# A change to a kernel

A Trainium2 kernel in raw Bass. Each change is traced through the code before it is run; then its result is given, and at the end why.

## The inputs

The reference program's inputs, by name, type and shape:

~~~text
L0_attn_Z_in: float32 [4, 256, 256]
L0_attn_A_l: float32 [32, 32]
L0_attn_r_l: float32 [1]
L0_attn_B_l: float32 [32, 32]
L0_attn_C_l: float32 [32, 32]
L0_ffn_rn_pre1: float32 [256]
L0_ffn_rn_pre2: float32 [256]
L0_ffn_rn_post1: float32 [256]
L0_ffn_rn_post2: float32 [256]
L0_ffn_rn_post: float32 [256]
L0_ffn_w_gate: float32 [256, 1024]
L0_ffn_w_up: float32 [256, 1024]
L0_ffn_w_down: float32 [1024, 256]
L0_ffn_router_w: float32 [256, 8]
L0_ffn_router_scale: float32 [256]
L0_ffn_per_expert_scale: float32 [8]
L0_ffn_we_gate: float32 [8, 256, 128]
L0_ffn_we_up: float32 [8, 256, 128]
L0_ffn_we_down: float32 [8, 128, 256]
L1_attn_w_dkv: float32 [128, 256]
L1_attn_w_q: float32 [256, 256]
L1_attn_w_uk: float32 [256, 128]
L1_attn_w_uv: float32 [256, 128]
L1_attn_w_o: float32 [256, 256]
L1_ffn_wg: float32 [256, 8]
L1_ffn_w1: float32 [8, 128, 256]
L1_ffn_w2: float32 [8, 256, 128]
~~~

## The kernel

This version passes the check below. Parts that the changes do not touch are left out, as marked.

~~~python
from collections import namedtuple
from contextlib import ExitStack
import concourse.bass as bass
from concourse import mybir
F32 = mybir.dt.float32
F32R = mybir.dt.float32r
U32 = mybir.dt.uint32
ALU = mybir.AluOpType
ACT = mybir.ActivationFunctionType
AX = mybir.AxisListType
P = 128
D = 256
TOKENS = 1024
TILES = TOKENS // P
BT = 4
BLK = BT * P
KC = D // P
E = 8
J0 = 8
U0 = J0 + E
U1 = E
LN_EPS = 1e-5
RMS_EPS = 1e-6
ROOT = float(D) ** -0.5
SA = 32
HEADS = 16
HD = D // HEADS
SLOT = 32
SEQ = 256
LAG = 2
STAGES = ["ffn0", "attn0", "ffn0", "ffn1", "attn1", "ffn1"]
WA = 2 * D + 2 * P + D + D + 2 * D
W_Q, W_C, W_K, W_V, W_O = 0, 2 * D, 3 * D, 4 * D, 5 * D
ROWS = 3 * HD
STEP = 64
Stage = namedtuple("Stage", "s kind p k before after d0 d1")
FAR = 3.0e38
NA = 3
N_SETUP = 6
def program(nc, x_in, w0, w1, wr, pre, posts, att0, r0, ident_in, cap_in, iota_in, wa, sel_in, bias_in, out,
            stages=STAGES):
    with ExitStack() as ctx:
        def sb(name, shape, dt=F32):
            return ctx.enter_context(nc.sbuf_tensor(name, shape, dt))
        def sem(name):
            return ctx.enter_context(nc.semaphore(name))
        ps = ctx.enter_context(nc.psum_tensor("ps", [P, 8, 512], F32))
# ... lines 48 to 53 left out
        NST = 2
# ... lines 55 to 61 left out
        ident = sb("ident", [P, P])
# ... lines 63 to 68 left out
        macc = sb("macc", [P, BT, D])
# ... lines 70 to 104 left out
        with ExitStack() as first:
            def sb0(name, shape, dt=F32R):
                return first.enter_context(nc.sbuf_tensor(name, shape, dt))
# ... lines 108 to 110 left out
            w0d_l = sb0("w0d_l", [P, U0, D])
        wa_h = sb("wa_h", [P, WA], F32R)
        wa_l = sb("wa_l", [P, WA], F32R)
        sel = sb("sel", [P, 4, 4, P], F32R)
        bias = sb("bias", [P, 3 * P])
        ch = sb("ch", [P, BLK], F32R)
        cl = sb("cl", [P, BLK], F32R)
        qh = sb("qh", [P, 2, BLK], F32R)
        ql = sb("ql", [P, 2, BLK], F32R)
        kh, kl = ah, al
        qs = sb("qs", [P, HEADS // 2, BLK], F32R)
        ks = sb("ks", [P, HEADS // 2, BLK], F32R)
        va = sb("va", [P, BT, HEADS, SLOT])
        pb = sb("pb", [P, 4, 3 * P])
        pbt = sb("pbt", [P, 2, 4, 3 * P])
        wa_raw = va[:, :, :, :].rearrange("p t h s -> p (t h s)")[:, 0:WA]
        sel_raw = pbt[:, :, :, :].rearrange("p g j q -> p (g j q)")[:, 0:16 * P]
        ot = [b[:, :, :].rearrange("p s (g q) -> p (s g) q", q=SEQ) for b in (gel, act32)]
        on = comb[:, 0:2, :]
        oth = sb("oth", [P, 2, KC, P], F32R)
        otl = sb("otl", [P, 2, KC, P], F32R)
        mark = sb("mark", [P, 1])
        nmin = sb("nmin", [P, 4, 2])
        rec = sb("rec", [P, 2, HEADS])
        x_in_s = [sem(f"x_loaded{b}") for b in range(2)]
        ident_s = sem("ident_loaded")
# ... lines 137 to 210 left out
        sta_s = sem("stack_by_act")
        std_s = sem("stack_by_dve")
        s_ps = sem("scores_in_psum")
        sm_s = sem("scores_biased")
        exp_s = sem("probs_ready")
        t_ps = sem("probs_t_in_psum")
        ptd_s = sem("probs_t_by_dve")
        pta_s = sem("probs_t_by_act")
        pv_ps = sem("pv_in_psum")
        ot_s = sem("out_t_ready")
        ob_ps = sem("out_back_in_psum")
# ... lines 222 to 224 left out
        oth_s = sem("out_hi")
        otl_s = sem("out_lo")
        y_ps = sem("attn1_out_in_psum")
        yt_s = sem("attn1_tile_added")
        block = ctx.enter_context(nc.Block())
        plan, blocks = [], {"ffn0": 0, "ffn1": 0, "attn0": 0, "attn1": 0}
        for s, kind in enumerate(stages):
# ... lines 232 to 237 left out
        for st in plan:
# ... lines 239 to 241 left out
        def zt_count(p):
            return sum(1 for st in plan if st.kind != "attn0" for b in range(2) if st.p + b <= p)
        def units(st, b, kind):
            return {"ffn0": U0, "ffn1": U1}[kind] * ({"ffn0": st.d0, "ffn1": st.d1}[kind] + b * (st.kind == kind))
        def before(st, b):
            return st.kind if b else st.before
        blocks_before_attn1 = [st.d1 for st in plan if st.kind == "attn1"][0] if "attn1" in stages else 0
        def prepare_at(st, b):
            return 5 if b == 0 else 4
        last_ffn0 = max(st.s for st in plan if st.kind == "ffn0")
        WL = 4
        TK = 11
        by_act = (1, 3)
        def copied(hd):
            mine = [j for j in range(4) if (j in by_act) == (hd % 4 in by_act)]
            return pta_s if hd % 4 in by_act else ptd_s, len(mine) * (hd // 4) + mine.index(hd % 4) + 1
        def pv_bank(g):
            return 2 if g % 8 == 7 else 5
        def score_bank(hd):
            return hd % (2 * HEADS) % 3
        def turn_bank(hd):
            return (3, 4, 6)[hd % 3]
        def out_bank(n, t):
            return 5 if t and n % 2 else 7
        @block.sync
        def _(sp):
            def load_x(b):
                sp.dma_start(x[:, BT * b:BT * (b + 1), :],
                             x_in[BLK * b:BLK * (b + 1), :].rearrange("(t p) d -> p t d", p=P)).then_inc(x_in_s[b], 16)
            load_x(0)
            for u in range(U0 + U1):
                if u >= NST:
                    sp.wait_ge(w_lo, u - NST + 1)
                src, n = (w0[u], 3 * D) if u < U0 else (w1[u - U0], 2 * D)
                sp.dma_start(stage[:, u % NST, 0:n], src).then_inc(stage_s[u % NST], 16)
                if u == NST - 1:
                    load_x(1)
            if "attn1" in stages:
                for b in range(2):
                    sp.wait_ge(x_s[b], last_ffn0 + 1)
                sp.dma_start(wa_raw, wa).then_inc(wa_s, 16)
                sp.dma_start(sel_raw, sel_in.rearrange("p a b c -> p (a b c)")).then_inc(sel_in_s, 16)
                sp.dma_start(bias[:, :], bias_in).then_inc(sel_in_s, 16)
            for b in range(2):
                sp.wait_ge(x_s[b], len(stages))
                sp.dma_start(out[BLK * b:BLK * (b + 1), :].rearrange("(t p) d -> p t d", p=P),
                             x[:, BT * b:BT * (b + 1), :]).then_inc(out_s, 16)
            sp.wait_ge(out_s, 32)
        @block.gpsimd
        def _(pool):
# ... lines 292 to 296 left out
            def ln_scale(p):
                if p >= norms:
                    return
                kind = stages[p // 2]
                if kind == "ffn0":
                    mul, add = 1.0 + RMS_EPS, RMS_EPS * LN_EPS
                else:
                    mul, add = 1.0, LN_EPS
                pool.wait_ge(mv_s, p + 1)
                if p:
                    pool.wait_ge(zs_s, p)
                nc.gpsimd.tensor_scalar(zs_e[:, :], mv[:, :, 1], mul, add, ALU.mult, ALU.add).then_inc(zse_s, 1)
                pool.wait_ge(zse_s, p + 1)
                if p:
                    pool.wait_ge(z_s, p)
                nc.gpsimd.tensor_tensor(zs[:, :], zs_e[:, :], half[:, :], ALU.pow).then_inc(zs_s, 1)
            def rms(i, squares, ready, fb, mul, add):
                pool.wait_ge(squares, fb + 1)
                nc.gpsimd.tensor_scalar(ssq_e[:, i, :], ssq[:, i, :], mul, add, ALU.mult, ALU.add).then_inc(rms_e_s, 1)
                state["rms"] += 1
                pool.wait_ge(rms_e_s, state["rms"])
                nc.gpsimd.tensor_tensor(rinv[:, i, :], ssq_e[:, i, :], half[:, :], ALU.pow).then_inc(ready, 1)
            def split_squares(fb, count):
                for k, st in enumerate(st for st in plan if st.kind == "attn0"):
                    if fb == st.d0 - 1:
                        pool.wait_ge(vsq_s, 2 * k + count)
            def moe_rms(fb):
                split_squares(fb, 1)
                rms(1, msq_s, rm_s, fb, 1.0 / D, RMS_EPS)
            def sum_rms(fb):
                split_squares(fb, 2)
                rms(2, csq_s, rc_s, fb, 4.0 / D, 4.0 * RMS_EPS)
            def hidden_lo(st, b):
                for c in range(U1):
                    n = U1 * (st.k + b) + c
                    slot = (U0 * f0 + n) % NA
                    pool.wait_ge(ah1_s, n + 1)
                    if n >= NA:
                        pool.wait_ge(down1_s, n - NA + 1)
                    nc.gpsimd.tensor_tensor(al[:, slot, :], act32[:, n % 2, :], ah[:, slot, :].bitcast(F32),
                                            ALU.subtract).then_inc(al1_s, 1)
                    if before(st, b) == "ffn0" and c == 1:
                        moe_rms(f0 - 1)
                        pool.wait_ge(mn_s, f0)
                        nc.gpsimd.tensor_tensor(comb[:, :, :], comb[:, :, :], tmp[:, :, :], ALU.add).then_inc(comb_s, 1)
                    if before(st, b) == "ffn0" and c == 4:
                        sum_rms(f0 - 1)
                    if c == prepare_at(st, b):
                        ln_scale(st.p + b + 1)
                    if st.k + b == 1 and c >= U1 - WL and "attn1" in stages:
                        i = c - (U1 - WL)
                        cols = slice(i * WA // WL, (i + 1) * WA // WL)
                        if i == 0:
                            pool.wait_ge(wah_s, 1)
                        nc.gpsimd.tensor_tensor(wa_l[:, cols], wa_raw[:, cols], wa_h[:, cols].bitcast(F32),
                                                ALU.subtract).then_inc(wal_s, 1)
            ln_scale(0)
            for st in plan:
                for b in range(2):
                    if st.kind == "ffn1":
                        hidden_lo(st, b)
                    else:
                        ln_scale(st.p + b + 1)
                    if st.kind == "ffn0":
                        rms(0, dsq_s, rd_s, st.k + b, 1.0 / D, RMS_EPS)
                    if st.kind == "ffn0" and not (b and st.after == "ffn1"):
                        moe_rms(st.k + b)
                        sum_rms(st.k + b)
                if st.kind == "ffn1" and st.k == 0 and "attn1" in stages:
                    pool.wait_ge(wal_s, WL)
                    nc.gpsimd.memset(va[:, :, :, :], 0.0).then_inc(wal_s, 1)
                    pool.wait_ge(wal_s, WL + 1)
                    nc.gpsimd.memset(va[:, :, :, HD:HD + 1], 1.0).then_inc(wal_s, 1)
        @block.tensor
        def _(pe):
            def split3(o, lh, ll, rh, rl, start, stop, **kw):
                pe.matmul(o, lh, rh, start=start, stop=False, **kw)
                pe.matmul(o, ll, rh, start=False, stop=False, **kw)
                return pe.matmul(o, lh, rl, start=False, stop=stop, **kw)
            def transposes(p):
                pe.wait_ge(z_s, p + 1)
                if p == 0:
                    pe.wait_ge(ident_s, 16)
                for kc in range(KC):
                    for t in range(BT):
                        mm = pe.transpose(ps[:, kc, t * P:(t + 1) * P], z2[:, p % 2, t, kc * P:(kc + 1) * P],
                                          ident[:, :])
                mm.then_inc(zt_s, 1)
            def logits_t(which, bank, first):
                if first:
                    pe.wait_ge(wr_split, 1)
                for kc in range(KC):
                    mm = split3(ps[:, bank, :], wr_h[:, which, kc, :], wr_l[:, which, kc, :],
                                zh[:, kc, :], zl[:, kc, :], kc == 0, kc == KC - 1)
                mm.then_inc(lgt_ps_s, 1)
            def logits(bank, n):
                pe.wait_ge(lgt_s, n + 1)
                for t in range(BT):
                    mm = pe.transpose(ps[:, bank, t * E:(t + 1) * E], lgt[:, t * P:(t + 1) * P], ident[0:E, 0:E])
                mm.then_inc(lg_ps_s, 1)
            def left_downs(st, b):
                if before(st, b) == "ffn0":
                    for i in (LAG, 1):
                        down0(units(st, b, "ffn0") - i)
                if before(st, b) == "ffn1":
                    for i in (LAG, 1):
                        down1(units(st, b, "ffn1") - i)
# ... lines 404 to 411 left out
            def split_ready(p):
                pe.wait_ge(zh_s, zt_count(p))
                pe.wait_ge(zl_s, zt_count(p))
# ... lines 415 to 513 left out
            def attn1(st):
                p = st.p
                for b in range(2):
# ... lines 517 to 551 left out
                    for s in range(4, HEADS):
                        stack(b, s)
                        if s == 11:
                            pe.wait_ge(sta_s, 8 * b + 5)
                            pe.wait_ge(v_s, b + 1)
                            scores(2 * HEADS * b)
                    for hb in range(2 * HEADS):
                        hd = 2 * HEADS * b + hb
                        if hb == 0:
                            continue
                        if hb < HEADS:
                            s = HEADS // 2 + hb // 2
                            pe.wait_ge(std_s if s % 2 else sta_s, 8 * b + s // 2 + 1)
                        if hb < 3:
                            pe.wait_ge((sta_s, std_s)[hb - 1], 8 * b + 7)
                        scores(hd)
                        if hb == 2:
                            pe.wait_ge(sta_s, 8 * (b + 1))
                            pe.wait_ge(std_s, 8 * (b + 1))
                            pe.wait_ge(v_s, b + 1)
                        if hb >= 3:
                            probs_turn(hd - 3)
                        if hb % 4 in (1, 2) and hb >= 8:
                            pv(hd // 4 - 2, hb % 4 - 1)
                        for i, (at, step) in enumerate(zip((7, 9, 12, 14), 2 * (out_back, out_turn, out_project))):
                            if hb == HEADS + at:
                                step(2 * b, i // 3)
                    probs_turn(2 * HEADS * (b + 1) - 3)
                    out_turn(2 * b, 1)
                    probs_turn(2 * HEADS * (b + 1) - 2)
                    for c in range(2):
                        pv(8 * (b + 1) - 2, c)
                    probs_turn(2 * HEADS * (b + 1) - 1)
                    if b == 0 or st.after:
                        transposes(p + b + 1)
                    out_project(2 * b, 1)
                    for c in range(2):
                        pv(8 * (b + 1) - 1, c)
                if st.after != "ffn1":
                    for step in (out_back, out_turn, out_project):
                        step(3, 0)
                        step(3, 1)
            def stack(b, s):
                half, i = divmod(s, HEADS // 2)
                m, pair = divmod(i, 4)
                if half == 0:
                    pe.wait_ge(qh_s, 2 * b + m + 1)
                    pe.wait_ge(ql_s, 2 * b + m + 1)
                else:
                    pe.wait_ge(kh_s, 2 * b + m + 1)
                    pe.wait_ge(kl_s, 2 * b + m + 1)
                if s == 2:
                    pe.wait_ge(ql_s, 2 * b + 2)
                if s == 3 and b == 0:
                    pe.wait_ge(acc_s, E * f0 + U1 * blocks_before_attn1)
                if s >= 4:
                    done = (HEADS * b + s - 4) // 2 + 1
                    pe.wait_ge(std_s if s % 2 else sta_s, done)
                hi, lo = (qh, ql) if half == 0 else (kh, kl)
                pe.matmul(ps[:, 1 + s % 4, :], sel[:, 2 * half, pair, :], hi[:, m, :], start=True, stop=False)
                pe.matmul(ps[:, 1 + s % 4, :], sel[:, 2 * half + 1, pair, :], lo[:, m, :], start=False, stop=True)\
                  .then_inc(st_ps, 1)
            def scores(hd):
                t0, h = (hd // HEADS % 2) * SEQ, hd % HEADS
                r0, r1 = STEP * (h % 2), STEP * (h % 2) + ROWS
                if hd >= 3:
                    pe.wait_ge(exp_s, hd - 2)
                pe.matmul(ps[:, score_bank(hd), 0:P], qs[r0:r1, h // 2, t0:t0 + P], ks[r0:r1, h // 2, t0:t0 + P],
                          start=True, stop=True)
                pe.matmul(ps[:, score_bank(hd), P:3 * P], qs[r0:r1, h // 2, t0 + P:t0 + 2 * P],
                          ks[r0:r1, h // 2, t0:t0 + 2 * P], start=True, stop=True).then_inc(s_ps, 1)
            def probs_turn(hd):
                pe.wait_ge(exp_s, hd + 1)
                if hd >= 3:
                    pe.wait_ge(*copied(hd - 3))
                for c in range(3):
                    mm = pe.transpose(ps[:, turn_bank(hd), c * P:(c + 1) * P], pb[:, hd % 4, c * P:(c + 1) * P],
                                      ident[:, :])
                mm.then_inc(t_ps, 1)
            def pv(g, c):
                n, gi = divmod(g, 4)
                if c == 0:
                    for j in (2, 3):
                        pe.wait_ge(*copied(4 * g + j))
                    if g and pv_bank(g) == 5:
                        pe.wait_ge(ot_s, g)
                for j in range(4):
                    o = ps[SLOT * j:SLOT * (j + 1), pv_bank(g), g % 2 * SEQ + c * P:(g % 2 + 1) * SEQ]
                    mm = pe.matmul(o, va[:, 2 * (n % 2) + c, 4 * gi + j, :],
                                   pbt[:, g % 2, j, c * SEQ:SEQ + c * P], start=c == 0, stop=c == 1,
                                   skip_group_check=True, tile_position=(0, SLOT * j))
                if c == 1:
                    mm.then_inc(pv_ps, 1)
            def out_back(n, t):
                pe.wait_ge(ot_s, 4 * (n + 1))
                if n:
# ... lines 648 to 656 left out
            def out_turn(n, t):
                pe.wait_ge(on_s, 2 * n + t + 1)
                for kc in range(KC):
                    mm = pe.transpose(ps[:, out_bank(n, t), kc * P:(kc + 1) * P], on[:, t, kc * P:(kc + 1) * P],
                                      ident[:, :])
                mm.then_inc(o2_ps, 1)
            def out_project(n, t):
                pe.wait_ge(oth_s, 2 * n + t + 1)
                pe.wait_ge(otl_s, 2 * n + t + 1)
                for kc in range(KC):
                    w = W_O + kc * D
                    mm = split3(ps[:, out_bank(n, t), 0:D], oth[:, t, kc, :], otl[:, t, kc, :],
                                wa_h[:, w:w + D], wa_l[:, w:w + D], kc == 0, kc == KC - 1)
                mm.then_inc(y_ps, 1)
# ... lines 671 to 720 left out
        def _(act):
# ... lines 722 to 733 left out
            def z_hi(p):
                act.wait_ge(zt_s, zt_count(p))
                for kc in range(KC):
                    a = nc.scalar.activation(zh[:, kc, :], ps[:, kc, :], ACT.Copy)
                a.then_inc(zh_s, 1)
# ... lines 739 to 745 left out
            def logits_t_out(n, bank):
                act.wait_ge(lgt_ps_s, n + 1)
                nc.scalar.activation(lgt, ps[0:E, bank, :], ACT.Copy).then_inc(lgt_s, 1)
            def exps(n):
                act.wait_ge(lsh_s, n + 1)
                nc.scalar.activation(lex[:, :, :], lsh[:, :, :], ACT.Exp).then_inc(lex_s, 1)
            def gelu(n):
                act.wait_ge(gu_s, n + 1)
                if n >= 2:
                    act.wait_ge(prod_s, n - 1)
                nc.scalar.activation(gel[:, n % 2, :], ps[:, 2 * (n % 2), :], ACT.Gelu_apprx_tanh).then_inc(gelu_s, 1)
            def act_hi(n):
                act.wait_ge(prod_s, n + 1)
                if n >= NA:
                    act.wait_ge(down_s, n - NA + 1)
                nc.scalar.activation(ah[:, n % NA, :], act32[:, n % 2, :], ACT.Copy).then_inc(ah_s, 1)
            def moe_squares(fb, tiles=BT):
                squares(1, lambda t: macc[:, t, :], (acc_s, E * (fb + 1)), (dsq_s, fb + 1), msq_s, tiles)
            def sum_squares(fb, tiles=BT):
                squares(2, lambda t: comb[:, t, :], (comb_s, fb + 1), (msq_s, fb + 1), csq_s, tiles)
            def left_hi(st, b):
                if before(st, b) == "ffn0":
                    act_hi(units(st, b, "ffn0") - 1)
# ... lines 769 to 837 left out
            def attn1(st):
                p = st.p
                for b in range(2):
# ... lines 841 to 849 left out
                    act.wait_ge(c_ps, b + 1)
                    nc.scalar.activation(ch[:, :], ps[:, 0, :], ACT.Copy).then_inc(ch_s, 1)
                    for m in range(2):
                        act.wait_ge(k_ps, 2 * b + m + 1)
                        nc.scalar.activation(kh[:, m, :], ps[:, 5 + m, :], ACT.Copy).then_inc(kh_s, 1)
                    for s in range(0, HEADS, 2):
                        act.wait_ge(st_ps, HEADS * b + s + 1)
                        dst = (qs if s < HEADS // 2 else ks)[:, s % (HEADS // 2), :]
                        nc.scalar.activation(dst, ps[:, 1 + s % 4, :], ACT.Copy).then_inc(sta_s, 1)
                    for hb in range(2 * HEADS):
                        hd = 2 * HEADS * b + hb
                        if hb >= 4 and hd % 4 in by_act:
                            probs_t(hd - 4)
                        if hb == HEADS + 10:
                            out_hi(2 * b, 0)
                        act.wait_ge(sm_s, hd + 1)
                        if hd >= 4:
                            act.wait_ge(t_ps, hd - 3)
                        nc.scalar.activation(pb[:, hd % 4, 0:P], ps[:, score_bank(hd), 0:P], ACT.Exp,
                                             bias=nmin[:, hd % 4, 0:1], scale=-1.0)
                        nc.scalar.activation(pb[:, hd % 4, P:3 * P], ps[:, score_bank(hd), P:3 * P], ACT.Exp,
                                             bias=nmin[:, hd % 4, 1:2], scale=-1.0).then_inc(exp_s, 1)
                        if hb % 4 == 2 and hb >= 8:
                            out_t(hd // 4 - 2)
                    for i in (4, 3, 2, 1):
                        if (4 - i) in by_act:
                            probs_t(2 * HEADS * (b + 1) - i)
                    out_hi(2 * b, 1)
                    if b == 0 or st.after:
                        z_hi(p + b + 1)
                    out_t(8 * (b + 1) - 2)
                    out_t(8 * (b + 1) - 1)
                if st.after != "ffn1":
                    out_hi(3, 0)
                    out_hi(3, 1)
            def probs_t(hd):
                act.wait_ge(t_ps, hd + 1)
                if hd >= 8:
                    act.wait_ge(pv_ps, hd // 4 - 1)
                nc.scalar.activation(pbt[:, hd // 4 % 2, hd % 4, :], ps[:, turn_bank(hd), 0:3 * P], ACT.Copy)\
                  .then_inc(pta_s, 1)
            def out_t(g):
                act.wait_ge(pv_ps, g + 1)
                if g >= 8:
                    act.wait_ge(ob_ps, 2 * (g // 4 - 1))
                nc.scalar.activation(ot[g // 4 % 2][:, g % 4, :], ps[:, pv_bank(g), g % 2 * SEQ:(g % 2 + 1) * SEQ], ACT.Copy).then_inc(ot_s, 1)
            def out_hi(n, t):
                act.wait_ge(o2_ps, 2 * n + t + 1)
                nc.scalar.activation(oth[:, t, :, :].rearrange("p c q -> p (c q)"), ps[:, out_bank(n, t), 0:D], ACT.Copy)\
                  .then_inc(oth_s, 1)
# ... lines 900 to 935 left out
        def _(dve):
            steps = {"tk": 0}
            step = sem("setup_dve")
            V = nc.vector
# ... lines 940 to 994 left out
            def z_lo(p):
                dve.wait_ge(zh_s, zt_count(p))
                for kc in range(KC):
                    i = V.tensor_tensor(zl[:, kc, :], ps[:, kc, :], zh[:, kc, :].bitcast(F32), ALU.subtract)
                i.then_inc(zl_s, 1)
            def tstep(i):
                i.then_inc(tk, 1)
                steps["tk"] += 1
            def tdone():
                dve.wait_ge(tk, steps["tk"])
# ... lines 1005 to 1079 left out
            def act_lo(n):
                dve.wait_ge(ah_s, n + 1)
                if n >= NA:
                    dve.wait_ge(down_s, n - NA + 1)
                V.tensor_tensor(al[:, n % NA, :], act32[:, n % 2, :], ah[:, n % NA, :].bitcast(F32), ALU.subtract)\
                 .then_inc(al_s, 1)
# ... lines 1086 to 1115 left out
            def x_count(fb):
                return [st.s for st in plan if st.kind == "ffn0" and st.k == fb // 2 * 2][0] + 1
            def left_lo(st, b):
                left_acc(st, b, 3)
                if before(st, b) == "ffn0":
                    act_lo(units(st, b, "ffn0") - 1)
            def left_acc(st, b, i, later=False):
                if before(st, b) == "ffn0":
                    acc0(units(st, b, "ffn0") - i)
                if before(st, b) == "ffn1":
                    acc1(units(st, b, "ffn1") - i, later)
            def prepare(p, part):
                if p < norms:
                    (normalise if part else ln_stats)(p)
# ... lines 1130 to 1209 left out
            def stage_of(fb):
                return [st.s for st in plan if st.kind == "ffn1" and st.k == fb // 2 * 2][0]
# ... lines 1212 to 1223 left out
            def finish1(fb):
                b = fb % 2
                dve.wait_ge(acc_s, E * f0 + U1 * (fb + 1))
                xb = x[:, BT * b:BT * (b + 1), :]
                V.scalar_tensor_tensor(xb, macc1[:, :, :], 0.5, xb, ALU.mult, ALU.add).then_inc(x_s[b], 1)
            def attn1(st):
                p = st.p
                for b in range(2):
# ... lines 1232 to 1265 left out
                        if s == 13:
                            bias_min(2 * HEADS * b)
                        stack_out(b, s)
                    for hb in range(2 * HEADS):
                        hd = 2 * HEADS * b + hb
                        if hb in (HEADS + 8, HEADS + 15):
                            out_norm(2 * b, hb // (HEADS + 15))
                        if hb == HEADS + 11:
                            out_lo(2 * b, 0)
                        if hb == HEADS + 13:
                            out_add(p, 2 * b, 0)
                        if hb:
                            bias_min(hd)
                        if hb >= 4 and hd % 4 not in by_act:
                            probs_t(hd - 4)
                        if hb == 6 or hb == 10:
                            prepare(p + b + 1, hb // 8)
                    for i in (4, 3, 2, 1):
                        if (4 - i) not in by_act:
                            probs_t(2 * HEADS * (b + 1) - i)
                    out_lo(2 * b, 1)
                    out_add(p, 2 * b, 1)
                if st.after != "ffn1":
                    for t in range(2):
                        out_norm(3, t)
# ... lines 1291 to 1294 left out
            def stack_out(b, s):
                dve.wait_ge(st_ps, HEADS * b + s + 1)
                V.tensor_copy((qs if s < HEADS // 2 else ks)[:, s % (HEADS // 2), :], ps[:, 1 + s % 4, :])\
                 .then_inc(std_s, 1)
            def bias_min(hd):
                dve.wait_ge(s_ps, hd + 1)
                if hd >= 4:
                    dve.wait_ge(exp_s, hd - 3)
                if hd == 0:
                    dve.wait_ge(sel_in_s, 32)
                for c, (lo, hi) in enumerate(((0, P), (P, 3 * P))):
                    s = ps[:, score_bank(hd), lo:hi]
                    i = V.tensor_tensor_reduce(s, s, bias[:, lo:hi], 1.0, FAR, ALU.add, ALU.min,
                                               nmin[:, hd % 4, c:c + 1])
                i.then_inc(sm_s, 1)
            def probs_t(hd):
                dve.wait_ge(t_ps, hd + 1)
                if hd >= 8:
                    dve.wait_ge(pv_ps, hd // 4 - 1)
                V.tensor_copy(pbt[:, hd // 4 % 2, hd % 4, :], ps[:, turn_bank(hd), 0:3 * P]).then_inc(ptd_s, 1)
            def out_norm(n, t):
                c = 2 * n + t + 1
                dve.wait_ge(ob_ps, c)
                if c > 2:
                    dve.wait_ge(o2_ps, c - 2)
                o = ps[:, out_bank(n, t), :].rearrange("p (h s) -> p h s", s=SLOT)
                V.reciprocal(rec[:, t, :], o[:, :, HD]).then_inc(rec_s, 1)
                dve.wait_ge(rec_s, c)
                V.tensor_tensor(on[:, t, :].rearrange("p (h d) -> p h d", d=HD), o[:, :, 0:HD],
                                rec[:, t, :].rearrange("p (h o) -> p h o", o=1).broadcast_to([P, HEADS, HD]),
                                ALU.mult).then_inc(on_s, 1)
            def out_lo(n, t):
                dve.wait_ge(oth_s, 2 * n + t + 1)
                V.tensor_tensor(otl[:, t, :, :].rearrange("p c q -> p (c q)"), ps[:, out_bank(n, t), 0:D],
                                oth[:, t, :, :].rearrange("p c q -> p (c q)").bitcast(F32), ALU.subtract)\
                 .then_inc(otl_s, 1)
            def out_add(p, n, t):
                c = 2 * n + t + 1
                dve.wait_ge(y_ps, c)
                xt = x[:, 2 * n + t, :]
                V.tensor_tensor(xt, xt, ps[:, out_bank(n, t), 0:D], ALU.add).then_inc(yt_s, 1)
                if t == 1 and n % 2:
                    dve.wait_ge(yt_s, c)
                    V.memset(mark[:, :], 0.0).then_inc(x_s[n // 2], 1)
# ... lines 1339 to 1406 left out
def kernel(**inputs):
# ... lines 1408 to 1421 left out
    pre = np.stack([f[n].reshape(KC, P) for n in ("rn_pre1", "rn_pre2", "router_scale")]).transpose(2, 0, 1)
    posts = np.concatenate([f["rn_post1"], f["rn_post2"], f["rn_post"], f["per_expert_scale"]])
    att0 = np.concatenate([a["L0_attn_A_l"].T, a["L0_attn_B_l"], a["L0_attn_C_l"]], axis=1)
    cap = np.full((P, 1), 3.4028235e38, np.float32)
    cap[P - 1] = 0.0
    t = {n: a["L1_attn_" + n].T for n in ("w_q", "w_dkv", "w_uk", "w_uv", "w_o")}
    chunks = {n: v.reshape(-1, P, v.shape[1]).transpose(1, 0, 2).reshape(P, -1) for n, v in t.items()}
    wa = np.concatenate([chunks[n] for n in ("w_q", "w_dkv", "w_uk", "w_uv", "w_o")], axis=1)
    sel = np.zeros((P, 4, 4, P), np.float32)
    for pair in range(4):
        for e in range(2):
            for r in range(HD):
                for part, kinds in enumerate(((0, 2), (1, 2), (0, 3))):
                    for kind in kinds:
                        sel[(2 * pair + e) * HD + r, kind, pair, STEP * e + HD * part + r] = 1.0
    q, j = np.arange(SEQ)[:, None], np.arange(SEQ)[None, :]
    far = np.where(j <= q, 0.0625 * (q - j), FAR).astype(np.float32)
    bias = np.concatenate([far[:P, :P], far[P:, :]], axis=1)
    arrays = {
        "x": a["L0_attn_Z_in"].reshape(TOKENS, D), "w0": w0, "w1": w1, "wr": wr, "pre": pre, "posts": posts,
        "att0": att0, "r0": a["L0_attn_r_l"], "ident": np.eye(P, dtype=np.float32), "cap": cap,
        "iota": np.tile(np.arange(E, dtype=np.float32), BT), "wa": wa, "sel": sel, "bias": bias,
    }
    arrays = {k: np.ascontiguousarray(v) for k, v in arrays.items()}
    nc = bacc.Bacc("TRN2", target_bir_lowering=False, num_devices=1)
    args = [nc.dram_tensor(f"in_{k}_dram", v.shape, mybir.dt.from_np(v.dtype), kind="ExternalInput").ap()
            for k, v in arrays.items()]
    out = nc.dram_tensor("out_dram", (TOKENS, D), F32, kind="ExternalOutput").ap()
# ... lines 1450 to 1453 left out
~~~

## The check

Each version is built for the chip and then run in the instruction-level simulator with its race detector on. The run must end, and the outputs must be finite and agree with the reference within bounds. A version can fail by a data race, a semaphore race, a deadlock, NaN or inf, wrong values, a read of memory that it has not written, or a refusal by the build. The simulator fills memory that was never written with NaN and refuses most reads of bytes that still belong to an earlier tile.

## Change 1, to the kernel above

~~~diff
--- before.py
+++ after.py
@@ -33,6 +33,11 @@
 W_Q, W_C, W_K, W_V, W_O = 0, 2 * D, 3 * D, 4 * D, 5 * D
 ROWS = 3 * HD
 STEP = 64
+GROUP = 4
+ONE_ROW, LATE_ROW = 2 * GROUP, 32
+TURN = 6
+SUM = 12
+OUT_STEPS = (27, 29, 32, 34, 36, 38)
 Stage = namedtuple("Stage", "s kind p k before after d0 d1")
 FAR = 3.0e38
 NA = 3
@@ -111,8 +116,8 @@
             w0d_l = sb0("w0d_l", [P, U0, D])
         wa_h = sb("wa_h", [P, WA], F32R)
         wa_l = sb("wa_l", [P, WA], F32R)
-        sel = sb("sel", [P, 4, 4, P], F32R)
-        bias = sb("bias", [P, 3 * P])
+        sel = sb("sel", [P, 5, 4, P], F32R)
+        bias = sb("bias", [P, 4 * P])
         ch = sb("ch", [P, BLK], F32R)
         cl = sb("cl", [P, BLK], F32R)
         qh = sb("qh", [P, 2, BLK], F32R)
@@ -121,16 +126,17 @@
         qs = sb("qs", [P, HEADS // 2, BLK], F32R)
         ks = sb("ks", [P, HEADS // 2, BLK], F32R)
         va = sb("va", [P, BT, HEADS, SLOT])
-        pb = sb("pb", [P, 4, 3 * P])
         pbt = sb("pbt", [P, 2, 4, 3 * P])
+        shift = macc[:, :, :].rearrange("p t d -> p (t d)").rearrange("p (s c m) -> p s c m", s=2, c=4)
+        shift_t = sb("shift_t", [P, 2, 3 * P], F32R)
         wa_raw = va[:, :, :, :].rearrange("p t h s -> p (t h s)")[:, 0:WA]
-        sel_raw = pbt[:, :, :, :].rearrange("p g j q -> p (g j q)")[:, 0:16 * P]
+        sel_raw = pbt[:, :, :, :].rearrange("p g j q -> p (g j q)")[:, 0:20 * P]
         ot = [b[:, :, :].rearrange("p s (g q) -> p (s g) q", q=SEQ) for b in (gel, act32)]
         on = comb[:, 0:2, :]
         oth = sb("oth", [P, 2, KC, P], F32R)
         otl = sb("otl", [P, 2, KC, P], F32R)
         mark = sb("mark", [P, 1])
-        nmin = sb("nmin", [P, 4, 2])
+        nmin = sb("nmin", [P, 2, 2, 4])
         rec = sb("rec", [P, 2, HEADS])
         x_in_s = [sem(f"x_loaded{b}") for b in range(2)]
         ident_s = sem("ident_loaded")
@@ -212,10 +218,14 @@
         std_s = sem("stack_by_dve")
         s_ps = sem("scores_in_psum")
         sm_s = sem("scores_biased")
+        shz_s = sem("shift_constants")
+        shh_s = sem("shift_hi")
+        shl_s = sem("shift_lo")
+        sht_ps = sem("shift_t_in_psum")
+        sht_s = sem("shift_t_ready")
+        t_ps = sem("scores_t_in_psum")
         exp_s = sem("probs_ready")
-        t_ps = sem("probs_t_in_psum")
-        ptd_s = sem("probs_t_by_dve")
-        pta_s = sem("probs_t_by_act")
+        cap_s = sem("probs_masked")
         pv_ps = sem("pv_in_psum")
         ot_s = sem("out_t_ready")
         ob_ps = sem("out_back_in_psum")
@@ -251,16 +261,12 @@
         last_ffn0 = max(st.s for st in plan if st.kind == "ffn0")
         WL = 4
         TK = 11
-        by_act = (1, 3)
-        def copied(hd):
-            mine = [j for j in range(4) if (j in by_act) == (hd % 4 in by_act)]
-            return pta_s if hd % 4 in by_act else ptd_s, len(mine) * (hd // 4) + mine.index(hd % 4) + 1
         def pv_bank(g):
-            return 2 if g % 8 == 7 else 5
+            return 6 if g % 8 == 7 else 5
         def score_bank(hd):
-            return hd % (2 * HEADS) % 3
-        def turn_bank(hd):
-            return (3, 4, 6)[hd % 3]
+            return hd % 2
+        def turned_bank(hd):
+            return 3 + hd % 2
         def out_bank(n, t):
             return 5 if t and n % 2 else 7
         @block.sync
@@ -350,6 +356,11 @@
                             pool.wait_ge(wah_s, 1)
                         nc.gpsimd.tensor_tensor(wa_l[:, cols], wa_raw[:, cols], wa_h[:, cols].bitcast(F32),
                                                 ALU.subtract).then_inc(wal_s, 1)
+            def mask(hd):
+                pool.wait_ge(exp_s, hd + 1)
+                both = pbt[:, hd // 4 % 2, hd % 4, 0:2 * P].rearrange("p (c q) -> p c q", c=2)
+                cap = bias[:, 3 * P:4 * P].rearrange("p (o q) -> p o q", o=1).broadcast_to([P, 2, P])
+                nc.gpsimd.tensor_tensor(both, both, cap, ALU.min).then_inc(cap_s, 1)
             ln_scale(0)
             for st in plan:
                 for b in range(2):
@@ -357,6 +368,9 @@
                         hidden_lo(st, b)
                     else:
                         ln_scale(st.p + b + 1)
+                    if st.kind == "attn1":
+                        for hd in range(2 * HEADS * b, 2 * HEADS * (b + 1)):
+                            mask(hd)
                     if st.kind == "ffn0":
                         rms(0, dsq_s, rd_s, st.k + b, 1.0 / D, RMS_EPS)
                     if st.kind == "ffn0" and not (b and st.after == "ffn1"):
@@ -367,6 +381,13 @@
                     nc.gpsimd.memset(va[:, :, :, :], 0.0).then_inc(wal_s, 1)
                     pool.wait_ge(wal_s, WL + 1)
                     nc.gpsimd.memset(va[:, :, :, HD:HD + 1], 1.0).then_inc(wal_s, 1)
+                    nc.gpsimd.memset(shift[:, :, :, :], 0.0).then_inc(shz_s, 1)
+                    pool.wait_ge(shz_s, 1)
+                    for r in range(2):
+                        c = STEP * r
+                        nc.gpsimd.memset(shift[:, :, :, c + ONE_ROW:c + ONE_ROW + 1], 1.0)
+                        i = nc.gpsimd.memset(shift[:, :, 3, c + LATE_ROW:c + LATE_ROW + 1], 1.0)
+                    i.then_inc(shz_s, 1)
         @block.tensor
         def _(pe):
             def split3(o, lh, ll, rh, rl, start, stop, **kw):
@@ -555,36 +576,32 @@
                             pe.wait_ge(sta_s, 8 * b + 5)
                             pe.wait_ge(v_s, b + 1)
                             scores(2 * HEADS * b)
-                    for hb in range(2 * HEADS):
+                    for hb in range(2 * HEADS + SUM):
                         hd = 2 * HEADS * b + hb
-                        if hb == 0:
-                            continue
-                        if hb < HEADS:
+                        if 0 < hb < HEADS:
                             s = HEADS // 2 + hb // 2
                             pe.wait_ge(std_s if s % 2 else sta_s, 8 * b + s // 2 + 1)
-                        if hb < 3:
-                            pe.wait_ge((sta_s, std_s)[hb - 1], 8 * b + 7)
-                        scores(hd)
+                        if hb == 1:
+                            pe.wait_ge(sta_s, 8 * b + 7)
+                        if 0 < hb < 2 * HEADS:
+                            scores(hd)
                         if hb == 2:
                             pe.wait_ge(sta_s, 8 * (b + 1))
                             pe.wait_ge(std_s, 8 * (b + 1))
                             pe.wait_ge(v_s, b + 1)
-                        if hb >= 3:
-                            probs_turn(hd - 3)
-                        if hb % 4 in (1, 2) and hb >= 8:
-                            pv(hd // 4 - 2, hb % 4 - 1)
-                        for i, (at, step) in enumerate(zip((7, 9, 12, 14), 2 * (out_back, out_turn, out_project))):
-                            if hb == HEADS + at:
-                                step(2 * b, i // 3)
-                    probs_turn(2 * HEADS * (b + 1) - 3)
-                    out_turn(2 * b, 1)
-                    probs_turn(2 * HEADS * (b + 1) - 2)
-                    for c in range(2):
-                        pv(8 * (b + 1) - 2, c)
-                    probs_turn(2 * HEADS * (b + 1) - 1)
-                    if b == 0 or st.after:
-                        transposes(p + b + 1)
-                    out_project(2 * b, 1)
+                        if hb % GROUP == 1 and GROUP < hb < 2 * HEADS + GROUP:
+                            shift_turn(hd // GROUP - 1)
+                        if TURN <= hb < 2 * HEADS + TURN:
+                            scores_t(hd - TURN)
+                        if hb % GROUP == 0 and hb >= SUM:
+                            for c in range(2):
+                                pv((hd - SUM) // GROUP, c)
+                        if hb in OUT_STEPS:
+                            i = OUT_STEPS.index(hb)
+                            (out_back, out_turn, out_project)[i % 3](2 * b, i // 3)
+                        if hb == 2 * HEADS + 1 and (b == 0 or st.after):
+                            pe.wait_ge(sm_s, 2 * HEADS * (b + 1))
+                            transposes(p + b + 1)
                     for c in range(2):
                         pv(8 * (b + 1) - 1, c)
                 if st.after != "ffn1":
@@ -614,31 +631,45 @@
             def scores(hd):
                 t0, h = (hd // HEADS % 2) * SEQ, hd % HEADS
                 r0, r1 = STEP * (h % 2), STEP * (h % 2) + ROWS
-                if hd >= 3:
-                    pe.wait_ge(exp_s, hd - 2)
+                if hd >= 2:
+                    pe.wait_ge(sm_s, hd - 1)
                 pe.matmul(ps[:, score_bank(hd), 0:P], qs[r0:r1, h // 2, t0:t0 + P], ks[r0:r1, h // 2, t0:t0 + P],
                           start=True, stop=True)
                 pe.matmul(ps[:, score_bank(hd), P:3 * P], qs[r0:r1, h // 2, t0 + P:t0 + 2 * P],
                           ks[r0:r1, h // 2, t0:t0 + 2 * P], start=True, stop=True).then_inc(s_ps, 1)
-            def probs_turn(hd):
-                pe.wait_ge(exp_s, hd + 1)
-                if hd >= 3:
-                    pe.wait_ge(*copied(hd - 3))
-                for c in range(3):
-                    mm = pe.transpose(ps[:, turn_bank(hd), c * P:(c + 1) * P], pb[:, hd % 4, c * P:(c + 1) * P],
-                                      ident[:, :])
-                mm.then_inc(t_ps, 1)
+            def shift_turn(g):
+                if g == 0:
+                    pe.wait_ge(shz_s, 2)
+                pe.wait_ge(shl_s, g + 1)
+                if g:
+                    pe.wait_ge(sht_s, g)
+                for i, block in enumerate((3, 0, 2)):
+                    mm = pe.transpose(ps[:, 2, i * P:(i + 1) * P], shift[:, g % 2, block, :], ident[:, :])
+                mm.then_inc(sht_ps, 1)
+            def scores_t(hd):
+                t0, h = (hd // HEADS % 2) * SEQ, hd % HEADS
+                r0, r1 = STEP * (h % 2), STEP * (h % 2) + ROWS
+                bank = turned_bank(hd)
+                pe.wait_ge(sht_s, hd // GROUP + 1)
+                if hd >= 2:
+                    pe.wait_ge(exp_s, hd - 1)
+                pe.matmul(ps[:, bank, 0:3 * P], sel[r0:r0 + LATE_ROW + 1, 4, hd % GROUP, :],
+                          shift_t[r0:r0 + LATE_ROW + 1, hd // GROUP % 2, :], start=True, stop=False,
+                          skip_group_check=True)
+                pe.matmul(ps[:, bank, 0:P], ks[r0:r1, h // 2, t0 + P:t0 + 2 * P], qs[r0:r1, h // 2, t0 + P:t0 + 2 * P],
+                          start=False, stop=False, skip_group_check=True)
+                pe.matmul(ps[:, bank, P:3 * P], ks[r0:r1, h // 2, t0:t0 + P], qs[r0:r1, h // 2, t0:t0 + 2 * P],
+                          start=False, stop=True, skip_group_check=True).then_inc(t_ps, 1)
             def pv(g, c):
                 n, gi = divmod(g, 4)
                 if c == 0:
-                    for j in (2, 3):
-                        pe.wait_ge(*copied(4 * g + j))
+                    pe.wait_ge(cap_s, GROUP * (g + 1))
                     if g and pv_bank(g) == 5:
                         pe.wait_ge(ot_s, g)
                 for j in range(4):
                     o = ps[SLOT * j:SLOT * (j + 1), pv_bank(g), g % 2 * SEQ + c * P:(g % 2 + 1) * SEQ]
                     mm = pe.matmul(o, va[:, 2 * (n % 2) + c, 4 * gi + j, :],
-                                   pbt[:, g % 2, j, c * SEQ:SEQ + c * P], start=c == 0, stop=c == 1,
+                                   pbt[:, g % 2, j, P * (1 - c):P * (3 - 2 * c)], start=c == 0, stop=c == 1,
                                    skip_group_check=True, tile_position=(0, SLOT * j))
                 if c == 1:
                     mm.then_inc(pv_ps, 1)
@@ -856,38 +887,35 @@
                         act.wait_ge(st_ps, HEADS * b + s + 1)
                         dst = (qs if s < HEADS // 2 else ks)[:, s % (HEADS // 2), :]
                         nc.scalar.activation(dst, ps[:, 1 + s % 4, :], ACT.Copy).then_inc(sta_s, 1)
-                    for hb in range(2 * HEADS):
+                    for hb in range(2 * HEADS + SUM):
                         hd = 2 * HEADS * b + hb
-                        if hb >= 4 and hd % 4 in by_act:
-                            probs_t(hd - 4)
-                        if hb == HEADS + 10:
+                        if hb % GROUP == 1 and GROUP < hb < 2 * HEADS + GROUP:
+                            shift_out(hd // GROUP - 1)
+                        if TURN <= hb < 2 * HEADS + TURN:
+                            probs(hd - TURN)
+                        if hb % GROUP == 1 and hb > SUM:
+                            out_t((hd - SUM) // GROUP)
+                        if hb == OUT_STEPS[1] + 1:
                             out_hi(2 * b, 0)
-                        act.wait_ge(sm_s, hd + 1)
-                        if hd >= 4:
-                            act.wait_ge(t_ps, hd - 3)
-                        nc.scalar.activation(pb[:, hd % 4, 0:P], ps[:, score_bank(hd), 0:P], ACT.Exp,
-                                             bias=nmin[:, hd % 4, 0:1], scale=-1.0)
-                        nc.scalar.activation(pb[:, hd % 4, P:3 * P], ps[:, score_bank(hd), P:3 * P], ACT.Exp,
-                                             bias=nmin[:, hd % 4, 1:2], scale=-1.0).then_inc(exp_s, 1)
-                        if hb % 4 == 2 and hb >= 8:
-                            out_t(hd // 4 - 2)
-                    for i in (4, 3, 2, 1):
-                        if (4 - i) in by_act:
-                            probs_t(2 * HEADS * (b + 1) - i)
-                    out_hi(2 * b, 1)
-                    if b == 0 or st.after:
-                        z_hi(p + b + 1)
-                    out_t(8 * (b + 1) - 2)
+                        if hb == 2 * HEADS + 2 and (b == 0 or st.after):
+                            z_hi(p + b + 1)
+                        if hb == OUT_STEPS[4] + 1:
+                            out_hi(2 * b, 1)
                     out_t(8 * (b + 1) - 1)
                 if st.after != "ffn1":
                     out_hi(3, 0)
                     out_hi(3, 1)
-            def probs_t(hd):
+            def shift_out(g):
+                act.wait_ge(sht_ps, g + 1)
+                if g >= 2:
+                    act.wait_ge(t_ps, GROUP * (g - 1))
+                nc.scalar.activation(shift_t[:, g % 2, :], ps[:, 2, 0:3 * P], ACT.Copy).then_inc(sht_s, 1)
+            def probs(hd):
                 act.wait_ge(t_ps, hd + 1)
                 if hd >= 8:
-                    act.wait_ge(pv_ps, hd // 4 - 1)
-                nc.scalar.activation(pbt[:, hd // 4 % 2, hd % 4, :], ps[:, turn_bank(hd), 0:3 * P], ACT.Copy)\
-                  .then_inc(pta_s, 1)
+                    act.wait_ge(pv_ps, hd // GROUP - 1)
+                nc.scalar.activation(pbt[:, hd // GROUP % 2, hd % GROUP, :], ps[:, turned_bank(hd), 0:3 * P], ACT.Exp,
+                                     scale=-1.0).then_inc(exp_s, 1)
             def out_t(g):
                 act.wait_ge(pv_ps, g + 1)
                 if g >= 8:
@@ -1266,25 +1294,27 @@
                         if s == 13:
                             bias_min(2 * HEADS * b)
                         stack_out(b, s)
-                    for hb in range(2 * HEADS):
+                    for hb in range(2 * HEADS + SUM):
                         hd = 2 * HEADS * b + hb
-                        if hb in (HEADS + 8, HEADS + 15):
-                            out_norm(2 * b, hb // (HEADS + 15))
-                        if hb == HEADS + 11:
-                            out_lo(2 * b, 0)
-                        if hb == HEADS + 13:
-                            out_add(p, 2 * b, 0)
-                        if hb:
+                        if 0 < hb < 2 * HEADS:
                             bias_min(hd)
-                        if hb >= 4 and hd % 4 not in by_act:
-                            probs_t(hd - 4)
+                        if hb % GROUP == GROUP - 1 and hb < 2 * HEADS:
+                            shift_hi(hd // GROUP)
+                            shift_lo(hd // GROUP)
                         if hb == 6 or hb == 10:
                             prepare(p + b + 1, hb // 8)
-                    for i in (4, 3, 2, 1):
-                        if (4 - i) not in by_act:
-                            probs_t(2 * HEADS * (b + 1) - i)
-                    out_lo(2 * b, 1)
-                    out_add(p, 2 * b, 1)
+                        if hb == OUT_STEPS[0] + 1:
+                            out_norm(2 * b, 0)
+                        if hb == OUT_STEPS[1] + 2:
+                            out_lo(2 * b, 0)
+                        if hb == OUT_STEPS[2] + 1:
+                            out_add(p, 2 * b, 0)
+                        if hb == OUT_STEPS[3] + 1:
+                            out_norm(2 * b, 1)
+                        if hb == OUT_STEPS[4] + 2:
+                            out_lo(2 * b, 1)
+                        if hb == OUT_STEPS[5] + 1:
+                            out_add(p, 2 * b, 1)
                 if st.after != "ffn1":
                     for t in range(2):
                         out_norm(3, t)
@@ -1298,20 +1328,29 @@
                  .then_inc(std_s, 1)
             def bias_min(hd):
                 dve.wait_ge(s_ps, hd + 1)
-                if hd >= 4:
-                    dve.wait_ge(exp_s, hd - 3)
                 if hd == 0:
                     dve.wait_ge(sel_in_s, 32)
                 for c, (lo, hi) in enumerate(((0, P), (P, 3 * P))):
                     s = ps[:, score_bank(hd), lo:hi]
                     i = V.tensor_tensor_reduce(s, s, bias[:, lo:hi], 1.0, FAR, ALU.add, ALU.min,
-                                               nmin[:, hd % 4, c:c + 1])
+                                               nmin[:, hd // GROUP % 2, c, hd % GROUP:hd % GROUP + 1])
                 i.then_inc(sm_s, 1)
-            def probs_t(hd):
-                dve.wait_ge(t_ps, hd + 1)
-                if hd >= 8:
-                    dve.wait_ge(pv_ps, hd // 4 - 1)
-                V.tensor_copy(pbt[:, hd // 4 % 2, hd % 4, :], ps[:, turn_bank(hd), 0:3 * P]).then_inc(ptd_s, 1)
+            def shifts(g):
+                m = nmin[:, g % 2, :, :].rearrange("p c (o j) -> p c o j", o=1).broadcast_to([P, 2, 4, GROUP])
+                cols = shift[:, g % 2, :, :].rearrange("p (c r) (k m) -> p c (r k) m", c=2, k=2)
+                return m, cols[:, :, :, 0:GROUP], cols[:, :, :, GROUP:2 * GROUP]
+            def shift_hi(g):
+                m, hi, lo = shifts(g)
+                dve.wait_ge(sm_s, GROUP * (g + 1))
+                if g == 0:
+                    dve.wait_ge(shz_s, 2)
+                if g >= 2:
+                    dve.wait_ge(sht_ps, g - 1)
+                V.tensor_copy(hi.bitcast(F32R), m).then_inc(shh_s, 1)
+            def shift_lo(g):
+                m, hi, lo = shifts(g)
+                dve.wait_ge(shh_s, g + 1)
+                V.tensor_tensor(lo, m, hi, ALU.subtract).then_inc(shl_s, 1)
             def out_norm(n, t):
                 c = 2 * n + t + 1
                 dve.wait_ge(ob_ps, c)
@@ -1422,24 +1461,30 @@
     pre = np.stack([f[n].reshape(KC, P) for n in ("rn_pre1", "rn_pre2", "router_scale")]).transpose(2, 0, 1)
     posts = np.concatenate([f["rn_post1"], f["rn_post2"], f["rn_post"], f["per_expert_scale"]])
     att0 = np.concatenate([a["L0_attn_A_l"].T, a["L0_attn_B_l"], a["L0_attn_C_l"]], axis=1)
-    cap = np.full((P, 1), 3.4028235e38, np.float32)
-    cap[P - 1] = 0.0
+    corner = np.full((P, 1), 3.4028235e38, np.float32)
+    corner[P - 1] = 0.0
     t = {n: a["L1_attn_" + n].T for n in ("w_q", "w_dkv", "w_uk", "w_uv", "w_o")}
     chunks = {n: v.reshape(-1, P, v.shape[1]).transpose(1, 0, 2).reshape(P, -1) for n, v in t.items()}
     wa = np.concatenate([chunks[n] for n in ("w_q", "w_dkv", "w_uk", "w_uv", "w_o")], axis=1)
-    sel = np.zeros((P, 4, 4, P), np.float32)
+    sel = np.zeros((P, 5, 4, P), np.float32)
     for pair in range(4):
         for e in range(2):
             for r in range(HD):
                 for part, kinds in enumerate(((0, 2), (1, 2), (0, 3))):
                     for kind in kinds:
                         sel[(2 * pair + e) * HD + r, kind, pair, STEP * e + HD * part + r] = 1.0
+    for r in (0, STEP):
+        for j in range(GROUP):
+            sel[r + j, 4, j, :] = sel[r + GROUP + j, 4, j, :] = -1.0
+            sel[r + ONE_ROW, 4, j, :] = -0.0625 * np.arange(P)
+            sel[r + LATE_ROW, 4, j, :] = -0.0625 * P
     q, j = np.arange(SEQ)[:, None], np.arange(SEQ)[None, :]
-    far = np.where(j <= q, 0.0625 * (q - j), FAR).astype(np.float32)
-    bias = np.concatenate([far[:P, :P], far[P:, :]], axis=1)
+    far = np.where(j <= q, -0.0625 * j, FAR).astype(np.float32)
+    cap = np.where(q <= j, 3.4028235e38, 0.0).astype(np.float32)[:P, :P]
+    bias = np.concatenate([far[:P, :P], far[P:, :], cap], axis=1)
     arrays = {
         "x": a["L0_attn_Z_in"].reshape(TOKENS, D), "w0": w0, "w1": w1, "wr": wr, "pre": pre, "posts": posts,
-        "att0": att0, "r0": a["L0_attn_r_l"], "ident": np.eye(P, dtype=np.float32), "cap": cap,
+        "att0": att0, "r0": a["L0_attn_r_l"], "ident": np.eye(P, dtype=np.float32), "cap": corner,
         "iota": np.tile(np.arange(E, dtype=np.float32), BT), "wa": wa, "sel": sel, "bias": bias,
     }
     arrays = {k: np.ascontiguousarray(v) for k, v in arrays.items()}
~~~

### Trace

1. Hunks in order.
 - Constants GROUP=4, ONE_ROW=8, LATE_ROW=32, TURN=6, SUM=12, OUT_STEPS.
 - `sel` grows to 5 kinds and `bias` to 4P. `pb` goes. `shift` is a view of `macc`, `shift_t` is new, `sel_raw` takes 20P, `nmin` becomes [2,2,4].
 - Semaphores shz, shh, shl, sht_ps, sht and cap are added. `ptd_s`, `pta_s` and `copied` go.
 - Banks: scores 0/1, turned 3/4, pv 5 with 6 for g%8==7, shift turn in 2.
 - Pool: `mask`, and memsets of `shift`.
 - PE: new head loop over `range(2 * HEADS + SUM)`, `shift_turn`, `scores_t`, new `pv` operands.
 - ACT: `shift_out`, `probs`, new loop.
 - DVE: `shift_hi`, `shift_lo`, new loop.
 - Host: `sel` kind 4, `far`, `cap`.

2. Space and shapes. `sel` adds 2048 B, `bias` 512, `shift_t` 3072, `nmin` 32, and `pb` frees 6144, so the total shrinks. `macc` is 4*256=1024 words, which is 2*4*128. `sel_raw` is 2560 of the 3072 words of `pbt`. The copy of `sel_raw` into `sel` is left out.

3. Arithmetic: does the transposed score equal the old exponent?
 - `shifts` splits blocks as `(c r)`, so `nmin` half 0 goes to blocks 0,1 and half 1 to blocks 2,3. Row halves are 64 apart.
 - `shift_turn` takes blocks (3, 0, 2), matching columns late-key/late-query, early/early, early/late.
 - `sel` kind 4 has -1 on rows j and 4+j, -0.0625*key on row 8 and -8 on row 32, which is set only in block 3.
 - The sum is s - 0.0625*key - min, and `scale=-1.0` gives the softmax numerator. Dropping 0.0625*q changes nothing after normalisation.
 - `mask` covers columns 0:2P, the two diagonal blocks, with 0 where key > query.
 - `pv` c=0 reads P:3P (early keys) and c=1 reads 0:P (late keys). These agree.

4. First bytes. Are rows 9 to 31 of `shift_t` ever unwritten? `memset(shift, 0.0)` covers all 1024 words, and `shz_s` 2 is waited on by `shift_hi(0)` and `shift_turn(0)`. The last reader of `macc` in ffn0 appears to be `moe_norm`, and Pool has met `pool.wait_ge(mn_s, f0)` before. Whether `macc1` shares those bytes is in lines left out.

5. Shift pipeline.
 - g=0: DVE at hb=3 waits `sm_s` 4, then writes hi, then lo after `shh_s` 1. PE at hb=5 waits `shl_s` 1 and transposes into bank 2. ACT at hb=5 copies. PE `scores_t(0)` at hb=6 waits `sht_s` 1.
 - g=2 rewrites slot 0: `shift_hi` waits `sht_ps` 1, `shift_out` waits `t_ps` 4, and `shift_turn` waits `sht_s` 2 for bank 2. Each reuse is closed by its own wait.
 - Three accumulating matmuls fill one bank: `start=True` over 0:3P, then two without it. The Trainium skill's PSUM page has bits set by the first write, so the later ones add.

6. Score banks. `scores(hd)` waits `sm_s` hd-1, so head hd-2 has left bank hd%2. `scores_t(hd)` waits `exp_s` hd-1 for bank 3+hd%2. The last stack outputs in banks 3 and 4 are covered by the hb==2 waits on `sta_s` and `std_s`, before hb=6. `transposes` at hb=33 writes banks 0,1 after `sm_s` 32(b+1). No conflict.

7. `pbt` slots. `probs(8)` waits `pv_ps` 1, so group 0 has been read. `mask(hd)` waits `exp_s` hd+1, and `pv(g)` waits `cap_s` 4(g+1). Pool reaches `mask(0)` only after `ln_scale`, which needs DVE at hb=6; PE needs `cap_s` first at hb=12, so there is no cycle.

8. Output steps. hb=27 `out_back` waits `ot_s` 4; `out_t(3)` is at ACT hb=25 after `pv(3)` at PE hb=24. DVE follows at 28, PE at 29, ACT at 30, DVE at 31, PE at 32, DVE at 33, then the second tile to hb=39. Order is consistent. The body of `out_back` is partly left out.

9. How many times does each `pv` run? The PE test is `hb % GROUP == 0 and hb >= SUM`, over hb 0..43.
 - The trips are hb=12→0, 16→1, 20→2, 24→3, 28→4, 32→5, 36→6 and 40→(40-12)//4=7.
 - So the loop already runs `pv(8b+7)`. After the loop the context lines `for c in range(2): pv(8 * (b + 1) - 1, c)` still stand. Group 7 is issued twice.
 - On ACT, `hb % GROUP == 1 and hb > SUM` gives 13→0 up to 41→7, and after the loop `out_t(8 * (b + 1) - 1)` stands too. Group 7 is copied twice.

10. Does a wait separate the second `pv(7)` from the first `out_t(7)`?
 - After hb=40 PE has nothing in hb 41 to 43: the last output step is 38, `scores_t` ends at 37, `transposes` is at 33.
 - The second `pv(7, 0)` waits `cap_s` 32, already met. Its other wait is `if g and pv_bank(g) == 5`, false for bank 6. The matmuls start at once.
 - The first `pv(7)` raises `pv_ps` to 8, and `out_t(7)` then reads `ps[:, 6, 256:512]` on ACT. Its `ot_s` increment is not awaited by PE.
 - So PE rewrites all four quadrants of bank 6, columns 256:512, unordered with ACT's read of the same words. The Trainium skill's PSUM page says such a pair in one bank and quadrant raises a collision and colliding readers get wrong data.

11. Consequences in block 1. Block 0 leaves `pv_ps` at 9. `out_t(8)` waits `pv_ps` 9, already met before `pv(8)`. `probs` waits are likewise one count short, and `ot_s` is one too high for `pv` and `out_back`. Every such wait loosens, so these can give further races rather than a hang.

12. Could bank 6 clash in block 1 as well? `k` goes to banks 5 and 6 (`ps[:, 5 + m, :]`). Its PE lines are left out, so nothing is claimed.

13. Weighing. The arithmetic, the shift pipeline and the score banks close. The fault met first is in block 0 of attn1: the repeated `pv(7)` writing bank 6 while `out_t(7)` reads it, with no wait between and both started by the same completion. It does not depend on hidden lines. The loosened counts in block 1 come later. Forecast: the race detector reports a data race on PSUM bank 6.

Verdict before the run: it fails with a data race (chance of passing: 4 in 100).

### Result

The version was refused by the build.

~~~text
AssertionError: tensor_tensor on nc.gpsimd: min with in0 dt.float32, in1 dt.float32 and out dt.float32 has no Pool-engine datapath: with a floating-point out the Pool engine runs only pow, or add, subtract and mult on floating-point inputs (neuron-cc: NCC_IBIR766 "the Pool engine only supports pow/add/subtract/mult for float TensorTensor", or NCC_IXCG966 / NCC_IXCG083 when in0 is a 32- or 64-bit integer); use nc.vector.tensor_tensor
  line 1495, in kernel: program(nc, *args, out)
  line 296, in program: @block.gpsimd
  line 373, in _: mask(hd)
  line 363, in mask: nc.gpsimd.tensor_tensor(both, both, cap, ALU.min).then_inc(cap_s, 1)
~~~

## Trying a fix

The message refuses the call in `mask(hd)`: `nc.gpsimd.tensor_tensor(both, both, cap, ALU.min)` has float32 inputs and output, for which Pool runs only pow, add, subtract and mult. Lines 363 and 373 are the call and its use in Pool's loop. The change added both. No step of the trace tested the op; steps 3 and 7 took it as valid. A repair that keeps the `min` needs an engine that has it, after `exp_s` and before `pv` waits `cap_s`. Multiplying by 0 on Pool would turn an overflowed exponential into NaN, so VectorE takes the min. There `bias_min(0)` has also waited for `bias`, a wait Pool's `mask` lacked. Steps 9 to 11 name a further fault that the refusal hides: group 7 is issued at hb 40 and copied at hb 41, then both repeat after the loops. Those leftovers are removed too.

~~~diff
--- before.py
+++ after.py
@@ -357,9 +357,4 @@
                         nc.gpsimd.tensor_tensor(wa_l[:, cols], wa_raw[:, cols], wa_h[:, cols].bitcast(F32),
                                                 ALU.subtract).then_inc(wal_s, 1)
-            def mask(hd):
-                pool.wait_ge(exp_s, hd + 1)
-                both = pbt[:, hd // 4 % 2, hd % 4, 0:2 * P].rearrange("p (c q) -> p c q", c=2)
-                cap = bias[:, 3 * P:4 * P].rearrange("p (o q) -> p o q", o=1).broadcast_to([P, 2, P])
-                nc.gpsimd.tensor_tensor(both, both, cap, ALU.min).then_inc(cap_s, 1)
             ln_scale(0)
             for st in plan:
@@ -369,7 +364,4 @@
                     else:
                         ln_scale(st.p + b + 1)
-                    if st.kind == "attn1":
-                        for hd in range(2 * HEADS * b, 2 * HEADS * (b + 1)):
-                            mask(hd)
                     if st.kind == "ffn0":
                         rms(0, dsq_s, rd_s, st.k + b, 1.0 / D, RMS_EPS)
@@ -603,6 +595,4 @@
                             pe.wait_ge(sm_s, 2 * HEADS * (b + 1))
                             transposes(p + b + 1)
-                    for c in range(2):
-                        pv(8 * (b + 1) - 1, c)
                 if st.after != "ffn1":
                     for step in (out_back, out_turn, out_project):
@@ -902,5 +892,4 @@
                         if hb == OUT_STEPS[4] + 1:
                             out_hi(2 * b, 1)
-                    out_t(8 * (b + 1) - 1)
                 if st.after != "ffn1":
                     out_hi(3, 0)
@@ -1302,4 +1291,6 @@
                             shift_hi(hd // GROUP)
                             shift_lo(hd // GROUP)
+                        if TURN < hb <= 2 * HEADS + TURN:
+                            mask(hd - TURN - 1)
                         if hb == 6 or hb == 10:
                             prepare(p + b + 1, hb // 8)
@@ -1336,4 +1327,9 @@
                                                nmin[:, hd // GROUP % 2, c, hd % GROUP:hd % GROUP + 1])
                 i.then_inc(sm_s, 1)
+            def mask(hd):
+                dve.wait_ge(exp_s, hd + 1)
+                both = pbt[:, hd // 4 % 2, hd % 4, 0:2 * P].rearrange("p (c q) -> p c q", c=2)
+                cap = bias[:, 3 * P:4 * P].rearrange("p (o q) -> p o q", o=1).broadcast_to([P, 2, P])
+                V.tensor_tensor(both, both, cap, ALU.min).then_inc(cap_s, 1)
             def shifts(g):
                 m = nmin[:, g % 2, :, :].rearrange("p c (o j) -> p c o j", o=1).broadcast_to([P, 2, 4, GROUP])
~~~

VectorE has a float min. `mask(hd)` runs one trip after ACT's `probs(hd)`: the last head of group g is masked at hb 4g+10, and PE needs it at 4g+12, so no waiting cycle appears. Each block raises `cap_s` by 32, and `pv_ps` and `ot_s` by 8. The risk lies in left-out lines: whether `macc1` shares `shift`, the copy of `sel`, and what guards bank 6 in block 1. A pass is somewhat likelier than not. Chance of passing: 66 in 100.

The patched version passed the check.

The run confirms that the build accepts the min on VectorE and that the check passes; the patched version was not run on a chip. The patch cures the fault and keeps the transposed scores, but gives up masking on Pool beside VectorE's work. "a wait Pool's `mask` lacked" names no hazard: its `exp_s` wait already came after `bias_min(0)`, through the shift and the scores. Removing the repeats was not tested alone.

## Why change 1 failed

The rule comes from the builder's message, which cites neuron-cc: on Pool, a `tensor_tensor` with a floating-point output has only a short list of operations, and min is not among them. Before the change the Pool `tensor_tensor` calls that are printed used `ALU.pow`, `ALU.subtract` and `ALU.add`. The mask came from `FAR` in `bias`, added and reduced by VectorE in `bias_min`, so it asked nothing of Pool.

On a chip. The build refuses this version, so no program exists and nothing reaches a chip.

The trace in hindsight. Step 7 treated `mask(hd)` only as a wait and an increment, and step 3 only as arithmetic. Neither asked whether Pool can run `ALU.min` on float32, although the line was printed. The hint was that min was new among the printed Pool `tensor_tensor` lines. A legality check ranks ahead of any race, since the build comes first. Step 13 is therefore false where it calls the repeated `pv(7)` the fault met first and forecasts a data race. Its "both started by the same completion" is also false: only `out_t(7)` waits for the completion of the first `pv(7)`, through `pv_ps`, while the second `pv(7)` follows the first in PE's queue with its `cap_s` wait already met.

Steps 9 and 10 hold as a reading of the code: hb=40 already gives group 7, and `pv(8 * (b + 1) - 1, c)` repeats it with no wait against `out_t`. The patched version drops both repeats and passes, but no run kept them with a legal mask, so the race itself is not shown (not run). Step 11's "rather than a hang" is likewise not run.

Step 4 rests the safety of `macc` on the wait on `mn_s` and on a last reader that it only supposes. The pass found no fault there, but the left-out lines that order it stay unseen.

To carry over. When a change gives an engine an ALU operation that no printed line of that engine uses, check that operation against the engine's datapath for the operand dtypes before tracing races; on Pool, a float32 `tensor_tensor` with `ALU.min` is refused.
